# Placement of the bias-row transpose in the TensorE opening sequence of the fused GNN and MoE kernel

A Trainium2 kernel in raw Bass, reviewed for correctness before it was run.

## The reference

~~~python
import numpy as np
import jax
import jax.numpy as jnp
def _softmax(x, axis=-1):
    return jax.nn.softmax(x, axis=axis)
def _gelu(x):
    return jax.nn.gelu(x, approximate=True)
def _silu(x):
    return jax.nn.silu(x)
def _sigmoid(x):
    return jax.nn.sigmoid(x)
def _layernorm(x, axis=-1, eps=1e-05):
    m = jnp.mean(x, axis=axis, keepdims=True)
    v = jnp.var(x, axis=axis, keepdims=True)
    return (x - m) / jnp.sqrt(v + eps)
def _scatter_add(tgt, idx, src, axis=0):
    return tgt.at[idx].add(src)
def _segment_sum(src, seg, n):
    return jax.ops.segment_sum(src, seg, n)
kernel_name = 'mk_gnn_ffn_d1_gnn_r8_2809fb'
def setup_inputs(seed: int=0):
    np.random.seed(seed)
    _w = jnp.asarray
    def _rec_inputs():
        import jax
        import jax.numpy as jnp
        _gk = jax.random.key(seed)
        x = -0.0005963 + 1.001 * jax.random.normal(jax.random.fold_in(_gk, 1), (384, 1024), jnp.float32)
        src = jax.random.randint(jax.random.fold_in(_gk, 2), (6144,), 0, 384, jnp.int32)
        dst = jax.random.randint(jax.random.fold_in(_gk, 3), (6144,), 0, 384, jnp.int32)
        _o = jnp.argsort(dst, stable=True)
        src = src[_o]
        dst = dst[_o]
        edge_type_5 = jax.random.randint(jax.random.fold_in(_gk, 12), (6144,), 0, 5, jnp.int32)
        return (x, src, dst, edge_type_5)
    x, src, dst, edge_type_5 = _rec_inputs()
    def _L0_gnn_setup():
        import jax, jax.numpy as jnp
        import numpy as np
        N = 384
        E = 12288
        IN_F = 1024
        OUT_F = 1024
        H = 16
        D = OUT_F // H
        NUM_ETYPES = 4
        def _build_mask(edge_index, edge_type, edge_type_weights, dtype):
            src, dst = (edge_index[0], edge_index[1])
            w = jax.nn.softplus(edge_type_weights)
            mask = jnp.full((N, N), -jnp.inf, dtype=dtype)
            mask = mask.at[src, dst].set(w[edge_type - 1])
            diag = jnp.diagonal(mask)
            idx = jnp.arange(N)
            mask = mask.at[idx, idx].set(jnp.where(jnp.isneginf(diag), w[3], diag))
            return mask
        key = jax.random.key(seed)
        ks = jax.random.split(key, 20)
        p = lambda k, shape: jax.random.normal(k, shape, dtype=jnp.float32) * 0.02
        return {'x': jax.random.normal(ks[0], (N, IN_F), dtype=jnp.float32), 'edge_index': jax.random.randint(ks[1], (2, E), 0, N), 'edge_type': jax.random.randint(ks[2], (E,), 1, NUM_ETYPES + 1), 'edge_type_weights': jnp.ones((NUM_ETYPES,), jnp.float32) + 0.1 * jax.random.normal(ks[3], (NUM_ETYPES,), dtype=jnp.float32), 'wq': p(ks[4], (OUT_F, IN_F)), 'bq': p(ks[5], (OUT_F,)), 'wk': p(ks[6], (OUT_F, IN_F)), 'bk': p(ks[7], (OUT_F,)), 'wv': p(ks[8], (OUT_F, IN_F)), 'bv': p(ks[9], (OUT_F,)), 'wiq': p(ks[10], (OUT_F, OUT_F)), 'biq': p(ks[11], (OUT_F,)), 'wik': p(ks[12], (OUT_F, OUT_F)), 'bik': p(ks[13], (OUT_F,)), 'wiv': p(ks[14], (OUT_F, OUT_F)), 'biv': p(ks[15], (OUT_F,)), 'wo': p(ks[16], (OUT_F, OUT_F)), 'bo': p(ks[17], (OUT_F,))}
    _L0_gnn_all = _L0_gnn_setup()
    _L0_gnn_in = {k: v for k, v in _L0_gnn_all.items() if k in ('edge_type_weights', 'wq', 'bq', 'wk', 'bk', 'wv', 'bv', 'wiq', 'biq', 'wik', 'bik', 'wiv', 'biv', 'wo', 'bo')}
    del _L0_gnn_all
    def _L0_ffn_setup():
        import jax, jax.numpy as jnp
        import numpy as np
        B, S, D = (2, 256, 1024)
        E, H, K = (8, 704, 2)
        N_RESERVED = 4
        key = jax.random.key(seed)
        ks = jax.random.split(key, 5)
        scale = 0.02
        x = jax.random.normal(ks[0], (B, S, D), dtype=jnp.float32)
        gate_w = jax.random.normal(ks[1], (E, D), dtype=jnp.float32) * scale
        w1 = jax.random.normal(ks[2], (E, D, H), dtype=jnp.float32) * scale
        w3 = jax.random.normal(ks[3], (E, D, H), dtype=jnp.float32) * scale
        w2 = jax.random.normal(ks[4], (E, H, D), dtype=jnp.float32) * scale
        return {'x': x, 'gate_w': gate_w, 'w1': w1, 'w2': w2, 'w3': w3}
    _L0_ffn_all = _L0_ffn_setup()
    _L0_ffn_in = {k: v for k, v in _L0_ffn_all.items() if k in ('gate_w', 'w1', 'w2', 'w3')}
    del _L0_ffn_all
    return {'x': x, 'src': src, 'dst': dst, 'edge_type_5': edge_type_5, 'L0_gnn_edge_type_weights': _L0_gnn_in['edge_type_weights'], 'L0_gnn_wq': _L0_gnn_in['wq'], 'L0_gnn_bq': _L0_gnn_in['bq'], 'L0_gnn_wk': _L0_gnn_in['wk'], 'L0_gnn_bk': _L0_gnn_in['bk'], 'L0_gnn_wv': _L0_gnn_in['wv'], 'L0_gnn_bv': _L0_gnn_in['bv'], 'L0_gnn_wiq': _L0_gnn_in['wiq'], 'L0_gnn_biq': _L0_gnn_in['biq'], 'L0_gnn_wik': _L0_gnn_in['wik'], 'L0_gnn_bik': _L0_gnn_in['bik'], 'L0_gnn_wiv': _L0_gnn_in['wiv'], 'L0_gnn_biv': _L0_gnn_in['biv'], 'L0_gnn_wo': _L0_gnn_in['wo'], 'L0_gnn_bo': _L0_gnn_in['bo'], 'L0_ffn_gate_w': _L0_ffn_in['gate_w'], 'L0_ffn_w1': _L0_ffn_in['w1'], 'L0_ffn_w2': _L0_ffn_in['w2'], 'L0_ffn_w3': _L0_ffn_in['w3']}
def reference(x, src, dst, edge_type_5, L0_gnn_edge_type_weights, L0_gnn_wq, L0_gnn_bq, L0_gnn_wk, L0_gnn_bk, L0_gnn_wv, L0_gnn_bv, L0_gnn_wiq, L0_gnn_biq, L0_gnn_wik, L0_gnn_bik, L0_gnn_wiv, L0_gnn_biv, L0_gnn_wo, L0_gnn_bo, L0_ffn_gate_w, L0_ffn_w1, L0_ffn_w2, L0_ffn_w3):
    import jax
    import jax.numpy as jnp
    def _L0_gnn_ref(x, edge_index, edge_type, edge_type_weights, wq, bq, wk, bk, wv, bv, wiq, biq, wik, bik, wiv, biv, wo, bo):
        import jax, jax.numpy as jnp
        import numpy as np
        N = 384
        E = 12288
        IN_F = 1024
        OUT_F = 1024
        H = 16
        D = OUT_F // H
        NUM_ETYPES = 4
        def _build_mask(edge_index, edge_type, edge_type_weights, dtype):
            src, dst = (edge_index[0], edge_index[1])
            w = jax.nn.softplus(edge_type_weights)
            mask = jnp.full((N, N), -jnp.inf, dtype=dtype)
            mask = mask.at[src, dst].set(w[edge_type - 1])
            diag = jnp.diagonal(mask)
            idx = jnp.arange(N)
            mask = mask.at[idx, idx].set(jnp.where(jnp.isneginf(diag), w[3], diag))
            return mask
        q = x @ wq.T + bq
        k = x @ wk.T + bk
        v = x @ wv.T + bv
        q2 = (q @ wiq.T + biq).reshape(N, H, D).transpose(1, 0, 2)
        k2 = (k @ wik.T + bik).reshape(N, H, D).transpose(1, 0, 2)
        v2 = (v @ wiv.T + biv).reshape(N, H, D).transpose(1, 0, 2)
        mask = _build_mask(edge_index, edge_type, edge_type_weights, x.dtype)
        scale = 1.0 / np.sqrt(D).astype(np.float32)
        scores = jnp.einsum('hnd,hmd->hnm', q2, k2) * scale + mask[None]
        attn = jax.nn.softmax(scores, axis=-1)
        out = jnp.einsum('hnm,hmd->hnd', attn, v2)
        out = out.transpose(1, 0, 2).reshape(N, OUT_F)
        return out @ wo.T + bo
    def _L0_ffn_ref(x, gate_w, w1, w2, w3):
        import jax, jax.numpy as jnp
        import numpy as np
        B, S, D = (2, 256, 1024)
        E, H, K = (8, 704, 2)
        N_RESERVED = 4
        b, s, d = x.shape
        T = b * s
        xf = x.reshape(T, d)
        logits = xf @ gate_w.T
        expert_ids = jnp.arange(E)
        logits = jnp.where(expert_ids[None, :] >= E - N_RESERVED, -jnp.inf, logits)
        weights = jax.nn.softmax(logits, axis=-1)
        top_w, top_idx = jax.lax.top_k(weights, K)
        top_w = top_w / jnp.sum(top_w, axis=-1, keepdims=True)
        cw = jnp.zeros((T, E), dtype=x.dtype).at[jnp.arange(T)[:, None], top_idx].add(top_w)
        h = jax.nn.silu(jnp.einsum('td,edh->teh', xf, w1)) * jnp.einsum('td,edh->teh', xf, w3)
        y = jnp.einsum('teh,ehd->ted', h, w2)
        out = jnp.einsum('te,ted->td', cw, y)
        return out.reshape(b, s, d)
    edge_index = jnp.stack([src, dst])
    x = x + _L0_gnn_ref(_layernorm(x, axis=-1), edge_index, edge_type_5, L0_gnn_edge_type_weights, L0_gnn_wq, L0_gnn_bq, L0_gnn_wk, L0_gnn_bk, L0_gnn_wv, L0_gnn_bv, L0_gnn_wiq, L0_gnn_biq, L0_gnn_wik, L0_gnn_bik, L0_gnn_wiv, L0_gnn_biv, L0_gnn_wo, L0_gnn_bo)
    x = x + _L0_ffn_ref(_layernorm(x, axis=-1)[None], L0_ffn_gate_w, L0_ffn_w1, L0_ffn_w2, L0_ffn_w3)[0]
    return x
_drawn_inputs = setup_inputs
def setup_inputs(seed=0):
    import zlib
    import numpy as np
    out = dict(_drawn_inputs(seed))
    spreads = {}
    factors = {'L0_gnn_edge_type_weights': 22.16,
     'L0_gnn_wq': 4.69,
     'L0_gnn_bq': 8.0,
     'L0_gnn_wk': 4.993,
     'L0_gnn_bk': 64.0,
     'L0_gnn_bv': 5.794,
     'L0_gnn_wiq': 4.964,
     'L0_gnn_biq': 8.0,
     'L0_gnn_wik': 4.603,
     'L0_gnn_bik': 64.0,
     'L0_gnn_biv': 4.081,
     'L0_gnn_bo': 2.73}
    for name, (base, spread) in spreads.items():
        noise = np.random.default_rng([zlib.crc32(name.encode()), seed]).standard_normal(out[name].shape)
        drawn = base * np.exp(spread * noise) if base else spread * noise
        out[name] = jnp.asarray(drawn.astype(out[name].dtype))
    for name, factor in factors.items():
        out[name] = (out[name] * factor).astype(out[name].dtype)
    return out
~~~

## The kernel before

This version passed the check below.

Parts that the change does not touch are left out, as marked.

~~~python
from contextlib import ExitStack
import concourse.bass as bass
from concourse import mybir
P = 128
F32 = mybir.dt.float32
F16 = mybir.dt.float16
BF16 = mybir.dt.bfloat16
I32 = mybir.dt.int32
ALU = mybir.AluOpType
ACT = mybir.ActivationFunctionType
AX = mybir.AxisListType
ds = bass.ds
W_SCALE = 64.0
W_BACK = 1.0 / W_SCALE
ABSENT = 1.0e30
EPS = 1e-5
SLOTS = 6
def gnn_moe_kernel(nc, x_d, src_d, dst_d, etype_d, etw_d, wq, bq, wk, bk, wv, bv, wiq, biq,
                   wik, bik, wiv, biv, wo, bo, gate_w, w1, w2, w3, out_d):
    N, D = x_d.shape
    T = N // P
    KD = D // P
    E = src_d.shape[0]
    NB = E // P
    DH = 64
    NE = 4
    HID = w1.shape[2]
    FULL = HID // P
    HALF = HID - FULL * P
    NS = NE * HID // P
# ... lines 31 to 33 left out
    with ExitStack() as ctx:
        def sb(name, shape, dt=F32):
            return ctx.enter_context(nc.sbuf_tensor(name, shape, dt))
        def sem(name):
            return ctx.enter_context(nc.semaphore(name))
        bank = [ctx.enter_context(nc.psum_tensor(f"bank{i}", [P, 512], F32)) for i in range(8)]
        turn_bank = bank[0:2]
        acc_bank = bank[2:4]
        score_bank = bank[4:6]
        t3_bank = bank[6]
# ... lines 44 to 59 left out
        biasq = sb("biasq", [P, KD])
        bias_rows = sb("bias_rows", [7 * KD, P])
        masked = [sb(f"masked{b}", [P, N]) for b in range(2)]
        probs = [sb(f"probs{b}", [P, N]) for b in range(2)]
# ... lines 64 to 73 left out
        mhalf = sb("mhalf", [P, T])
        ident = sb("ident", [P, P])
        upper = sb("upper", [P, P])
        iota_i = sb("iota_i", [P, N], I32)
# ... lines 78 to 93 left out
        OH = 4
# ... lines 95 to 127 left out
        edges_in = sem("edges_in")
        bias_in = sem("bias_in")
        bias_turned = sem("bias_turned")
        bias_ready = sem("bias_ready")
        etw_in = sem("etw_in")
# ... lines 133 to 195 left out
        WARM_UP = 24
        U_INNER = 3 * KD
        U_OUT = 6 * KD
        U_ALL = 7 * KD
        C_LN = 2 * T
        def c_base(r):
            return C_LN + 6 + 8 * (r - 2)
        C_OUT = c_base(9) + 2
# ... lines 204 to 211 left out
            if isinstance(r, int) and r == 9:
                return ["P5", "O"]
            return ["V", "P5", "P0", "O", "P1", "P2", "P3", "P4"]
        def turn_parity(what, first, r=None):
            return turn_order(first, r).index(what) % 2
        def f_w1(s):
            return 3 * s - 1 if not (isinstance(s, int) and s == 0) else 0
        def f_w3(s):
            return f_w1(s) + 1
        def f_w2(s):
            return 3 * s + (2 if isinstance(s, int) and s == NS - 1 else 4)
        w1_slot = [0, 3]
        w2_slot = [5, 2]
        def slot_count(slot, nth):
            return 16 * (nth + (11 if slot < 2 else 10))
        def w1_landed(s_half, par, w):
            return slot_count(w1_slot[par] + w, s_half + 1)
        def w2_landed(s_half, par):
            return slot_count(w2_slot[par], s_half + 1)
        inner = [(wiq, "q"), (wik, "k"), (wiv, "v")]
        rows = lambda w: w.rearrange("(r p) i -> r p i", p=P)
        @block.sync
        def _(sp):
            for t in range(T):
                sp.dma_start(x[:, t, :], x_d[P * t:P * (t + 1), :]).then_inc(x_in[t], 16)
            outer = [(w, i) for w in (wq, wk, wv) for i in range(2)]
            inner_w = [(w, i) for i in range(2) for w, _ in inner]
            for k, (w, i) in enumerate(outer):
                sp.dma_start(raw[k][:], rows(w)[i]).then_inc(raw_in[k], 16)
            def round_(it, blocks, base):
                for k, (w, i) in enumerate(blocks):
                    sp.wait_ge(w_turned, 12 * it + (2 * k - 10))
                    sp.dma_start(raw[k][:], rows(w)[base + i]).then_inc(raw_in[k], 16)
            with sp.Fori(1, 4) as it:
                round_(it, outer, 2 * it)
            with sp.Fori(4, 8) as it:
                round_(it, inner_w, 2 * it - 8)
            round_(8, [(wo, i) for i in range(6)], 0)
            round_(9, [(wo, i) for i in range(2)], 6)
            def load13(slot, w, e, col):
                dst = raw[slot][:].rearrange("p (k c) -> p k c", k=KD)
                sp.dma_start(dst, w[e].rearrange("(k p) c -> p k c", p=P)[:, :, ds(col, P)]
                             ).then_inc(raw_in[slot], 16)
            for s in range(2):
                for w, slot in ((w1, w1_slot[s]), (w3, w1_slot[s] + 1)):
                    sp.wait_ge(w_turned, 2 * (U_OUT + (6 if slot < 2 else 0) + slot) + 2)
                    dst = raw[slot][:].rearrange("p (k c) -> p k c", k=KD)
                    for half, e, col in ((0, 2 * s, HID - HALF), (1, 2 * s + 1, 0)):
                        sp.dma_start(dst[:, :, HALF * half:HALF * (half + 1)],
                                     w[e].rearrange("(k p) c -> p k c", p=P)[:, :, col:col + HALF]
                                     ).then_inc(raw_in[slot], 16)
            sp.wait_ge(w_turned, 2 * (U_OUT + 5) + 2)
            for half, row in ((0, HID - HALF), (1, 0)):
                sp.dma_start(raw[5][HALF * half:HALF * (half + 1), :], w2[half, row:row + HALF, :]
                             ).then_inc(raw_in[5], 16)
            def step_loads(i, e, first):
                par = e % 2
                s = 4 * i + (2 + e)
                col = P * i + (HALF if par else 0)
                for j, w in enumerate((w1, w3)):
                    sp.wait_ge(f_lo, f_w1(s - 2) + j + 1)
                    load13(w1_slot[par] + j, w, e, col)
                slot = w2_slot[1 - par]
                if first and e == 0:
                    sp.wait_ge(w_turned, 2 * (U_OUT + slot) + 2)
                    for half, row in ((0, HID - HALF), (1, 0)):
                        sp.dma_start(raw[slot][HALF * half:HALF * (half + 1), :],
                                     w2[2 + half, row:row + HALF, :]).then_inc(raw_in[slot], 16)
                    return
                pe_, pi = (NE - 1, i - 1) if e == 0 else (e - 1, i)
                row = P * pi + (HALF if pe_ % 2 else 0)
                sp.wait_ge(f_lo, f_w2(s - 3) + 1)
                sp.dma_start(raw[slot][:], w2[pe_][ds(row, P), :]
                             ).then_inc(raw_in[slot], 16)
            for e in range(NE):
                step_loads(0, e, True)
            with sp.Fori(1, FULL) as i:
                for e in range(NE):
                    step_loads(i, e, False)
            sp.wait_ge(f_lo, f_w2(NS - 3) + 1)
            sp.dma_start(raw[w2_slot[1]][:], w2[NE - 1, HID - P:HID, :]).then_inc(raw_in[w2_slot[1]], 16)
            for t in range(T):
                sp.wait_ge(res_ready, 2 * t + 2)
                sp.dma_start(out_d[P * t:P * (t + 1), :], res[:, t, :]).then_inc(out_done, 16)
            sp.wait_ge(out_done, 16 * T)
        @block.gpsimd
        def _(pool):
            steps = [0]
            def link(ins):
                steps[0] += 1
                ins.then_inc(pool_step, 1)
                pool.wait_ge(pool_step, steps[0])
            pool.memset(ident[:], 0.0)
            link(pool.memset(mhalf[:], -0.5))
            pool.affine_select(out=ident[:], in_=ident[:], compare_op=ALU.not_equal, fill=1.0, base=0,
                               pattern=[[-1, P]], channel_multiplier=1).then_inc(ident_ready, 1)
            pool.memset(upper[:], 1.0)
            pool.memset(before[:], 1.0)
            pool.memset(after[:], 1.0)
            pool.iota(batch_i[:], pattern=[[4, NB]], base=32, channel_multiplier=0)
            link(pool.iota(iota_i[:], pattern=[[1, N]], base=0, channel_multiplier=0))
            def rstd_of(t, step, count):
                pool.wait_ge(step, count)
                pool.tensor_tensor(rstd[:, t:t + 1], veps[:, t:t + 1], mhalf[:, t:t + 1], ALU.pow).then_inc(rstd_made, 1)
            for t in range(T):
                rstd_of(t, norm_step, 4 * t + 4)
            pool.affine_select(out=upper[:], in_=upper[:], compare_op=ALU.is_gt, fill=0.0, base=0,
                               pattern=[[1, P]], channel_multiplier=-1)
            pool.affine_select(out=before[:], in_=before[:], compare_op=ALU.is_gt, fill=0.0, base=0,
                               pattern=[[1, NE], [-1, NE]], channel_multiplier=0)
            pool.affine_select(out=after[:], in_=after[:], compare_op=ALU.is_gt, fill=0.0, base=0,
                               pattern=[[-1, NE], [1, NE]], channel_multiplier=0)
            pool.tensor_copy(batch_e[:], batch_i[:]).then_inc(consts, 1)
            pool.wait_ge(edge_step, 1)
            for n in range(NB // 4):
                pool.tensor_copy(keyb[:, 4 * n:4 * n + 4, :],
                                 edge[:, 3, 4 * n:4 * n + 4].unsqueeze(2).to_broadcast([P, 4, P])
                                 ).then_inc(keyb_ready, 1)
            link(pool.memset(diag_col[:], 0.0))
            pool.affine_select(out=diag_col[:], in_=diag_col[:], compare_op=ALU.not_equal, fill=1.0, base=0,
                               pattern=[[-P, T], [1, N]], channel_multiplier=-1)
            pool.tensor_copy(iota[:], iota_i[:])
            pool.tensor_scalar(diag_w[:], ident[:], 2.0 ** (30 - 127), None, ALU.mult).then_inc(consts, 1)
            for t in range(T):
                pool.wait_ge(types_ready, t + 1)
                for k in range(4):
                    ins = pool.tensor_tensor(negmask[:, t, :], negmask[:, t, :], type_part[:, t, k, :], ALU.add)
                    if k < 3:
                        link(ins)
                ins.then_inc(mask_ready, 1)
            for t in range(T):
                rstd_of(t, norm2_step, KD * T + 2 * (t + 1))
            pool.wait_ge(route_step, 11)
            for e in range(NE):
                ins = pool.tensor_copy(cwx[e], cw[:, :, e].unsqueeze(2).to_broadcast([P, T, P]))
            ins.then_inc(cwx_ready, 1)
        @block.tensor
        def _(pe):
            def turn3(c, out_bank_, srcs):
                for j in range(3):
                    mm = pe.transpose(out_bank_[:, P * j:P * (j + 1)], srcs(j), ident[:])
                mm.then_inc(t3_turned, 1)
            def layer_norm_turns(c0, t):
                pe.wait_ge(xn_ready, (T if c0 else 0) + t + 1)
                for c in (2 * t, 2 * t + 1):
                    if c0 + c >= 4:
                        pe.wait_ge(t3_split, c0 + c - 3)
                    for j in range(4):
                        k = 4 * (c % 2) + j
                        mm = pe.transpose(ln_bank[c % 4][:, P * j:P * (j + 1)], xn[:, t, P * k:P * (k + 1)], ident[:])
                    mm.then_inc(t3_turned, 1)
            def turn_w(it, k, first=False):
                pe.wait_ge(raw_in[k], 16 * (it + 1))
                for half in range(2):
                    if not first:
                        pe.wait_ge(w_lo, 12 * it + (2 * k - 1 + half))
                    for j in range(4):
                        kk = 4 * half + j
                        mm = pe.transpose(turn_bank[half][:, P * j:P * (j + 1)],
                                          raw[k][:, P * kk:P * (kk + 1)], ident[:])
                    mm.then_inc(w_turned, 1)
            def turn_next(it, k):
                turn_w(it if k < 5 else it + 1, (k + 1) % 6)
            def w_ready(it, k):
                pe.wait_ge(w_lo, 12 * it + (2 * k + 2))
            def product(acc, w, act, ks, last):
                for k in ks:
                    for wi, ai in ((0, 0), (0, 1), (1, 0)):
                        mm = pe.matmul(acc, w[wi][:, k, :], act[ai][:, k, :],
                                       start=(k == 0 and wi == 0 and ai == 0),
                                       stop=(k == KD - 1 and wi == 1))
                if last:
                    mm.then_inc(mm_done, 1)
            def key_turns(n):
                pe.wait_ge(keyb_ready, n + 1)
                if n >= 2:
                    pe.wait_ge(keys_compared, n - 1)
                for j in range(4):
                    mm = pe.transpose(score_bank[n % 2][:, P * j:P * (j + 1)], keyb[:, 4 * n + j, :], ident[:])
                mm.then_inc(keys_turned, 1)
            def diagonal(start):
                for t in range(T):
                    mm = pe.matmul(edge_bank[t][:, 0:N], diag_w[:], diag_col[:, t, :], start=start, stop=not start)
                if not start:
                    mm.then_inc(edges_summed, 1)
            def add_batch(it, n):
                pe.wait_ge(oh_ready, 16 * it + (n - 15))
                for t in range(T):
                    mm = pe.matmul(edge_bank[t][:, 0:N], oh_src[n % OH][:, P * t:P * (t + 1)], oh_dst[n % OH][:],
                                   start=False, stop=False)
                mm.then_inc(oh_used, 1)
            pe.wait_ge(ident_ready, 1)
            for _ in range(WARM_UP):
                pe.transpose(turn_bank[1][:, 0:P], ident[:], ident[:])
            layer_norm_turns(0, 0)
            turn_w(0, 0, first=True)
            pe.wait_ge(edges_f_ready, 1)
            for j in range(4):
                mm = pe.transpose(acc_bank[1][:, 64 * j:64 * j + NB], edges_f[:, j, :], ident[0:NB, 0:NB])
            mm.then_inc(edges_turned, 1)
            pe.wait_ge(bias_in, 16 * 7)
            pe.transpose(acc_bank[1][:, 256:256 + 7 * KD], bias_rows[:], ident[0:7 * KD, 0:7 * KD]).then_inc(bias_turned, 1)
            layer_norm_turns(0, 1)
            layer_norm_turns(0, 2)
            w_ready(0, 0)
            for t in range(T):
                pe.wait_ge(t3_split, 2 * (t + 1))
                cols = slice(P * t, P * (t + 1))
                product(acc_bank[0][:, cols], wb[0], [xt[0][:, :, cols], xt[1][:, :, cols]], range(KD), t == T - 1)
                if t == 0:
                    turn_next(0, 0)
            n = 0
            for k in range(1, 6):
                turn_next(0, k)
                w_ready(0, k)
                if k == 1:
                    pe.wait_ge(edge_step, 2)
                    pe.wait_ge(bias_ready, 1)
                else:
                    pe.wait_ge(y_hi, k - 1)
                    pe.wait_ge(y_ready, k - 1)
                product(acc_bank[k % 2][:, 0:N], wb[k % 3], xt, range(KD), True)
                for _ in range(keys_per_unit[k]):
                    key_turns(n)
                    n += 1
            pe.wait_ge(keys_compared, NB // 4)
            pe.wait_ge(consts, 2)
            diagonal(True)
            per_unit = [3, 3, 3, 3, 2, 2]
            with pe.Fori(1, 4) as it:
                n = 0
                for k in range(6):
                    turn_next(it, k)
                    w_ready(it, k)
                    pe.wait_ge(y_hi, 6 * it + (k - 1))
                    pe.wait_ge(y_ready, 6 * it + (k - 1))
                    product(acc_bank[k % 2][:, 0:N], wb[k % 3], xt, range(KD), True)
                    for _ in range(per_unit[k]):
                        add_batch(it, n)
                        n += 1
            diagonal(False)
            def att_step(r, par, k, scores, tail, first):
                a = 6 * r + (k - 6)
                tp = 1 - par
                if scores:
                    hh, t = k // 3, k % 3
                    lo, hi = DH * hh, DH * (hh + 1)
                    if k < 2:
                        pe.wait_ge(y_split, 2 * r + U_INNER)
                    if not (first and k < 2):
                        pe.wait_ge(masked_max, a - 1)
                    for n, (qi, ki) in enumerate(((0, 0), (0, 1), (1, 0))):
                        mm = pe.matmul(score_bank[k % 2][:, 0:N], q2[par][qi][lo:hi, P * t:P * (t + 1)],
                                       k2[par][ki][lo:hi, :], start=(n == 0), stop=(n == 2))
                    mm.then_inc(scored, 1)
                if (k == 0 and tail) or (k > 0 and scores):
                    c = turn_count(r, f"P{(k - 1) % 6}", first)
                    pe.wait_ge(prob_ready, a)
                    pe.wait_ge(t3_split, c)
                    turn3(c, t3_bank, lambda j: probs[(k - 1) % 2][:, P * j:P * (j + 1)])
                if (k < 2 and tail) or (k >= 2 and scores):
                    kk = (k - 2) % 6
                    vb = v2[tp if k < 2 else par]
                    hh = kk // 3
                    c = turn_count(r, f"P{kk}", first) if k >= 2 else None
                    if k >= 2:
                        pe.wait_ge(t3_split, c + 1)
                    elif k == 1:
                        pe.wait_ge(t3_split, turn_count(r, "P5", False) + 1)
                    else:
                        pe.wait_ge(t3_split, c_base(r))
                    if not (first and k == 2):
                        pe.wait_ge(att_ready, a - 2)
                    n = 0
                    for j in range(T):
                        for pi, vi in ((0, 0), (0, 1), (1, 0)):
                            mm = pe.matmul(pv_bank[:, 0:DH], pt[k % 2][pi][:, j, :],
                                           vb[vi][:, j, DH * hh:DH * (hh + 1)], start=(n == 0), stop=(n == 8))
                            n += 1
                    mm.then_inc(pv_done, 1)
            def value_turn(r, first):
                c = turn_count(r, "V", first)
                pe.wait_ge(y_ready, 3 * r + U_INNER)
                pe.wait_ge(t3_split, c)
                turn3(c, t3_bank, lambda j: yv[:, P * j:P * (j + 1)])
            def output_turn(r, tp):
                c = turn_count(r, "O", False)
                pe.wait_ge(att_ready, 6 * r - 6)
                pe.wait_ge(t3_split, c)
                turn3(c, t3_bank, lambda j: att[tp][:, j, :])
            def inner_phase(r, it, i, first, att_on, tail):
                for m, n in enumerate("qkv"):
                    k6 = 3 * i + m
                    turn_next(it, k6)
                    w_ready(it, k6)
                    if first:
                        pe.wait_ge(y_split, U_INNER - 4 + 2 * m)
                    pe.wait_ge(y_ready, 6 * it + (k6 - 1))
                    pe.wait_ge(y_hi, 2 * r + (U_INNER + (m == 2)) if not (first and m == 0) else U_INNER - 1)
                    acc = acc_bank[(i + m) % 2][:, 0:N]
                    product(acc, wb[m], proj[n], range(0, 1), False)
                    if m == 0 and att_on:
                        value_turn(r, not tail)
                    if m == 1 and tail:
                        output_turn(r, i)
                    product(acc, wb[m], proj[n], range(1, 3), False)
                    if att_on:
                        att_step(r, 1 - i, 2 * m, True, tail, not tail)
                    product(acc, wb[m], proj[n], range(3, 6), False)
                    if att_on:
                        att_step(r, 1 - i, 2 * m + 1, True, tail, not tail)
                    product(acc, wb[m], proj[n], range(6, KD), True)
            inner_phase(0, 4, 0, True, False, False)
            pe.wait_ge(types_ready, T)
            inner_phase(1, 4, 1, False, True, False)
            with pe.Fori(5, 8) as it:
                for i in range(2):
                    inner_phase(2 * it + (i - 8), it, i, False, True, True)
            def early(r, ks):
                product(acc_bank[r][:, 0:N], wb[r], ot, ks, False)
            turn_next(8, 0)
            w_ready(8, 0)
            pe.wait_ge(y_ready, U_OUT)
            value_turn(8, False)
            for k in range(6):
                if k == 2:
                    output_turn(8, 0)
                early(0, [k])
                att_step(8, 1, k, True, True, False)
            w_ready(8, 1)
            early(1, [0])
            att_step(9, 0, 0, False, True, False)
            early(1, [1, 2])
            att_step(9, 0, 1, False, True, False)
            early(1, [3, 4, 5])
            output_turn(9, 1)
            def out_turn(r):
                c = C_OUT + r
                pe.wait_ge(y_ready, U_OUT + r + 1)
                pe.wait_ge(t3_split, c)
                turn3(c, t3_bank, lambda j: ybuf[r % 2][:, P * j:P * (j + 1)])
            pe.wait_ge(t3_split, C_OUT)
            for r in range(KD):
                u = U_OUT + r
                if 1 <= r < KD - 1:
                    turn_w((u + 1) // 6, (u + 1) % 6)
                if r >= 2:
                    w_ready(u // 6, u % 6)
                    pe.wait_ge(y_ready, u - 1)
                acc = acc_bank[u % 2][:, 0:N]
                if r >= 2:
                    product(acc, wb[u % 3], ot, range(3), False)
                if r >= 1:
                    out_turn(r - 1)
                product(acc, wb[u % 3], ot, range(3 if r >= 2 else 6, KD), True)
            pe.wait_ge(gate_in, 16)
            pe.wait_ge(y_ready, U_ALL)
            for k in range(KD):
                mm = pe.transpose(acc_bank[1][:, NE * k:NE * (k + 1)], gate_n[:, P * k:P * (k + 1)], ident[0:NE, 0:NE])
            mm.then_inc(gate_turned, 1)
            out_turn(KD - 1)
            for t in range(T):
                layer_norm_turns(C_LN2, t)
            pe.wait_ge(t3_split, C_LN2 + C_LN)
            pe.wait_ge(gate_split, 1)
            for t in range(T):
                n = 0
                for k in range(KD):
                    for xi, gi in ((0, 0), (0, 1), (1, 0)):
                        mm = pe.matmul(acc_bank[1][:, 64 + NE * t:64 + NE * (t + 1)], xt[xi][:, k, P * t:P * (t + 1)],
                                       gt[gi][:, k, :], start=(n == 0), stop=(n == 3 * KD - 1))
                        n += 1
            mm.then_inc(logits_done, 1)
            def up(s, which):
                pe.wait_ge(f_lo, f_w1(s) + which + 1)
                if not (isinstance(s, int) and s == 0):
                    pe.wait_ge(gated, 2 * s - 1 + which)
                w = wb[which]
                for k in range(KD):
                    for wi, ai in ((0, 0), (0, 1), (1, 0)):
                        mm = pe.matmul(bank[which][:, 0:N], w[wi][:, k, :], xt[ai][:, k, :],
                                       start=(k == 0 and wi == 0 and ai == 0), stop=(k == KD - 1 and wi == 1))
                mm.then_inc(f_used, 1)
            def down(s, par, first=False, last=False):
                pe.wait_ge(f_lo, f_w2(s) + 1)
                pe.wait_ge(hid_split, s + 1)
                w = [wb[2][i][:].rearrange("p k c -> p (k c)") for i in range(2)]
                for t in range(T):
                    for half in range(2):
                        for n, (hi_, wi) in enumerate(((0, 0), (0, 1), (1, 0))):
                            mm = pe.matmul(out_bank[2 * t + half][:], ht[par][hi_][:, P * t:P * (t + 1)],
                                           w[wi][:, 512 * half:512 * (half + 1)],
                                           start=(first and n == 0), stop=(last and n == 2))
                        if last:
                            mm.then_inc(tile_done, 1)
                if not last:
                    mm.then_inc(f_used, 1)
            up(0, 0)
            up(0, 1)
            pe.wait_ge(cwx_ready, 1)
            for e in range(NE):
                for t in range(T):
                    mm = pe.transpose(bank[2 + e][:, P * t:P * (t + 1)], cwx[e][:, t, :], ident[:])
                mm.then_inc(cw_turned, 1)
            up(1, 0)
            up(1, 1)
            pe.wait_ge(cw_ready, NE)
            down(0, 0, first=True)
            with pe.Fori(0, FULL) as i:
                for e in range(NE):
                    s = 4 * i + (2 + e)
                    up(s, 0)
# ... lines 624 to 627 left out
        def _(act):
# ... lines 629 to 632 left out
            for n, b in enumerate((bq, bk, bv, biq, bik, biv, bo)):
                act.dma_start(bias_rows[KD * n:KD * (n + 1), :], b.rearrange("(r p) -> r p", p=P)).then_inc(bias_in, 16)
            def layer_norm_hi(c0, t):
                for c in (2 * t, 2 * t + 1):
# ... lines 637 to 654 left out
            def y_part(it, k, n, b, dst, count, scale):
                act.wait_ge(mm_done, 6 * it + (k + 1))
                act.activation(dst, acc_bank[k % 2][:, 0:N], ACT.Identity, bias=b, scale=scale).then_inc(y_hi, 1)
            act.wait_ge(bias_ready, 1)
            for k in range(6):
# ... lines 660 to 696 left out
            def inner_phase(r, it, i, att_on, tail):
                for m in range(3):
# ... lines 699 to 707 left out
                    if m == 0:
                        y_part(it, k6, 3, biasq[:, ds(r, 1)], q2[i][0][:], None, -0.125 * W_BACK)
                    elif m == 1:
                        y_part(it, k6, 4, bias[:, 4, ds(r, 1)], k2[i][0][:], None, W_BACK)
            inner_phase(0, 4, 0, False, False)
# ... lines 713 to 736 left out
            act.wait_ge(gate_turned, 1)
            act.activation(gt[0][:].rearrange("p k e -> p (k e)"), acc_bank[1][:, 0:NE * KD], ACT.Copy,
                           scale=W_SCALE).then_inc(gate_hi, 1)
            for t in range(T):
# ... lines 741 to 768 left out
        def _(dve):
# ... lines 770 to 824 left out
            dve.wait_ge(edges_turned, 1)
            dve.tensor_copy(edge[:, 3, :], acc_bank[1][:, 192:192 + NB]).then_inc(edge_step, 1)
            layer_norm_lo(0, 0, 2)
            dve.tensor_copy(edge[:, 0:3, :], acc_bank[1][:, 0:192].rearrange("p (j b) -> p j b", j=3)[:, :, 0:NB]
                            ).then_inc(edge_step, 1)
            dve.wait_ge(bias_turned, 1)
            dve.tensor_copy(bias[:].rearrange("p n r -> p (n r)"), acc_bank[1][:, 256:256 + 7 * KD]).then_inc(bias_ready, 1)
            dve.wait_ge(bias_ready, 1)
            link(dve.tensor_scalar(biasq[:], bias[:, 3, :], -0.125, None, ALU.mult), mask_step)
            def y_part(it, k, b, y, scale, hi_count=None):
                if hi_count is None:
                    dve.wait_ge(mm_done, 6 * it + (k + 1))
                else:
                    dve.wait_ge(y_hi, hi_count)
                dve.tensor_scalar(y, acc_bank[k % 2][:, 0:N], scale, b, ALU.mult, ALU.add).then_inc(y_ready, 1)
            def y_lo(u1, hi_count, y, hi_part, lo_part):
                dve.wait_ge(y_ready, u1)
# ... lines 842 to 948 left out
            def inner_phase(r, it, i, att_on, tail):
                for m in range(3):
# ... lines 951 to 962 left out
                    if m == 0:
                        y_part(it, k6, biasq[:, ds(r, 1)], ybuf[0][:], -0.125 * W_BACK, 2 * r + (U_INNER + 1))
                        y_lo(u1, 2 * r + (U_INNER + 1), ybuf[0][:], q2[i][0][:], q2[i][1][:])
                    elif m == 1:
                        y_part(it, k6, bias[:, 4, ds(r, 1)], ybuf[1][:], W_BACK, 2 * r + (U_INNER + 2))
                        y_lo(u1, 2 * r + (U_INNER + 2), ybuf[1][:], k2[i][0][:], k2[i][1][:])
# ... lines 969 to 1013 left out
            dve.wait_ge(gate_hi, 1)
            dve.scalar_tensor_tensor(out=gt[1][:].rearrange("p k e -> p (k e)"), in0=acc_bank[1][:, 0:NE * KD],
                                     scalar=W_SCALE, in1=gt[0][:].rearrange("p k e -> p (k e)"),
                                     op0=ALU.mult, op1=ALU.subtract).then_inc(gate_split, 1)
# ... lines 1018 to 1021 left out
            dve.wait_ge(logits_done, 1)
            logits = acc_bank[1][:, 64:64 + T * NE].rearrange("p (t e) -> p t e", e=NE)
            spread = lambda a: a.unsqueeze(2).to_broadcast([P, T, NE])
            link(dve.tensor_scalar(lg[:], logits, W_BACK, None, ALU.mult), route_step)
# ... lines 1026 to 1085 left out
_INS = ["x", "src", "dst", "edge_type_5", "L0_gnn_edge_type_weights", "L0_gnn_wq", "L0_gnn_bq", "L0_gnn_wk",
# ... lines 1087 to 1089 left out
def kernel(**inputs):
# ... lines 1091 to 1096 left out
    for name in _INS:
        a = _np.ascontiguousarray(inputs[name])
        arrays[f"in_{name}"] = a
        args.append(nc.dram_tensor(f"in_{name}", a.shape, _mybir.dt.from_np(a.dtype), kind="ExternalInput").ap())
    shape = tuple(inputs["x"].shape)
    args.append(nc.dram_tensor("out_0", shape, F32, kind="ExternalOutput").ap())
# ... lines 1103 to 1106 left out
~~~

## The change

The seven bias vectors are loaded as rows and turned once by TensorE into per-partition columns. The change takes that turn, and its wait for seven small DMAs, out of the early layer-norm transposes and issues it after the second tile of the first Q projection. TensorE can then proceed with the remaining layer-norm turns and the first product without stalling on the bias loads. The result is still in place before unit 1 takes over the same PSUM bank.

~~~diff
--- before.py
+++ after.py
@@ -408,10 +408,8 @@
             pe.wait_ge(edges_f_ready, 1)
             for j in range(4):
                 mm = pe.transpose(acc_bank[1][:, 64 * j:64 * j + NB], edges_f[:, j, :], ident[0:NB, 0:NB])
             mm.then_inc(edges_turned, 1)
-            pe.wait_ge(bias_in, 16 * 7)
-            pe.transpose(acc_bank[1][:, 256:256 + 7 * KD], bias_rows[:], ident[0:7 * KD, 0:7 * KD]).then_inc(bias_turned, 1)
             layer_norm_turns(0, 1)
             layer_norm_turns(0, 2)
             w_ready(0, 0)
             for t in range(T):
@@ -419,8 +417,12 @@
                 cols = slice(P * t, P * (t + 1))
                 product(acc_bank[0][:, cols], wb[0], [xt[0][:, :, cols], xt[1][:, :, cols]], range(KD), t == T - 1)
                 if t == 0:
                     turn_next(0, 0)
+                elif t == 1:
+                    pe.wait_ge(bias_in, 16 * 7)
+                    pe.transpose(acc_bank[1][:, 256:256 + 7 * KD], bias_rows[:],
+                                 ident[0:7 * KD, 0:7 * KD]).then_inc(bias_turned, 1)
             n = 0
             for k in range(1, 6):
                 turn_next(0, k)
                 w_ready(0, k)
~~~

## The check

The check is the build for the chip, then a run in the instruction-level simulator with its race detector on. The run must end, and the outputs must be finite and agree with the reference within bounds. The ways it can end:

A. it passes
B. a data race: two accesses to the same memory (SBUF, PSUM or DRAM) that nothing orders, a PSUM bank conflict among them
C. a semaphore race: a wait that different increments can meet, or an increment or clear that is not ordered with a wait and can change what the wait sees
D. deadlock or hang: instructions wait on each other for ever, whether the build finds the cycle, the simulator stops, or the run times out
E. NaN or inf turns up in an output or on the way
F. wrong values: finite, but they differ from the reference by more than the check allows
G. a read of memory that was never written or still holds another tile's data, or an access out of bounds
H. the build refuses the kernel: no space, an operand or instruction that the hardware rules do not allow, or a check of the builder such as low-precision accumulation
I. the chip stops the program with an error

## The review, before the run

**Operands and bank.** The transpose itself is unchanged: `bias_rows` is [56, 128], the identity slice is [56, 56], and the output is `acc_bank[1][:, 256:312]`. The edge turns use columns 0 to 239 of that bank (NB = 48), so no bytes overlap. The accumulations just before and after the new place are in `acc_bank[0]`, a different bank. A transpose into `acc_bank[1]` therefore clears no accumulation bits that matter. Safe.

**Reuse of `acc_bank[1]`.** Unit k = 1 writes this bank only after `pe.wait_ge(edge_step, 2)` and `pe.wait_ge(bias_ready, 1)`. The new transpose precedes both in PE program order, so the bank is drained before reuse. Safe.

**Bank conflict with the DVE edge copies.** No semaphore orders the bias transpose against the DVE edge copies from columns 0 to 239. The version before had the same unordered pair, with the two accesses closer in time, and it passed. This adds little risk.

**Counts.** `bias_in` receives 7 × 16 = 112 and is waited for at 112. `bias_turned` still gets one increment and `bias_ready` one. The number of events is unchanged; only their order on PE moves.

**Order across engines.** This is the place that deserves the least trust. Before, PE issued the bias turn straight after the edge turns. It needed only `bias_in`, a DMA count, and no further DVE work. Now these waits stand in front of it on PE:
- `layer_norm_turns(0, 2)` waits for `t3_split` at 1 and then 2.
- `w_ready(0, 0)` waits for `w_lo >= 2`.
- The t = 0 product waits for `t3_split >= 2`.
- `turn_next(0, 0)` waits for `w_lo` at 1 and 2.
- The t = 1 product waits for `t3_split >= 4`.

The DVE stream is not changed. It runs `wait_ge(edges_turned, 1)`, the first edge copy, `layer_norm_lo(0, 0, 2)`, the second edge copy, and then `dve.wait_ge(bias_turned, 1)`. DVE executes in order, so nothing later in its stream can raise `t3_split` or `w_lo` until PE has turned the biases.

`t3_split` counts chunks, two per token tile and six for the first layer norm. This follows from `pe.wait_ge(t3_split, c0 + c - 3)` and `2 * (t + 1)`. The arguments of `layer_norm_lo(0, 0, 2)` read most naturally as a chunk range, 0 and 1. That matches the old PE order, where only `layer_norm_turns(0, 0)` precedes the edge and bias turns. It also supplies exactly the 2 that `layer_norm_turns(0, 2)` needs.

On that reading `t3_split` stands at 2 when DVE reaches the bias wait. PE turns chunks 4 and 5, runs t = 0, and stops at `t3_split >= 4`. Chunks 2 and 3 would be split by a later DVE call, behind `bias_turned`. PE waits for DVE and DVE waits for PE, so neither can move.

**The escape.** If the last two arguments are token tiles, `t3_split` reaches 4 first and the t = 1 product can run. Then `w_lo` for unit 0 must also be produced before the DVE bias wait. The high halves that feed it must come before ACT's own `act.wait_ge(bias_ready, 1)`. Those lines are not shown. A failure of either condition stops PE even earlier, at `w_ready(0, 0)`.

**Values.** If the program does run, the same biases reach the same columns before any consumer, since ACT's use follows `bias_ready`. No numeric change and no unwritten read follow from the move.

The wait for the biases now sits behind work whose producer appears to be held by those same biases. Matching semaphore counts do not help against a cyclic order.

Chances: A 0.18, B 0.03, C 0.01, D 0.75, E 0.005, F 0.01, G 0.005, H 0.005, I 0.005.

Forecast: D.

## The result

The version failed with a data race.

~~~text
PsumBankConflict: PSUM bank conflict (core 0): PE WRITE(bank3) and the earlier DVE READ(bank3) both use PSUM bank 3, partitions 0-31, and nothing orders them: the earlier instruction is DVE instruction #30 and engine PE is only synchronized with DVE instructions through #26. Two engines may not access one 2048-byte PSUM bank within the same 32-partition quadrant at the same time, reads included and whether or not their bytes overlap (here partitions 0-127 on DVE and 0-127 on PE): the bank is one single-ported RAM per partition and the hardware does not arbitrate. On trn2 the NEFF runs to completion and NRT reports TRAINIUM_NC_ERROR_TYPE_PSUM_COLLISION (NRT_EXEC_COMPLETED_WITH_ERR, code 1004), a colliding read can return corrupted data and a colliding Activation or DVE write is mostly dropped; measured for every pairing of a PE write, an Activation read or write and a DVE read or write in one block, clean across quadrants and across banks. Order the two with a semaphore wait, or put them on different banks. (neuron-cc's scheduler fences such pairs, in a pass concourse does not run; Tile serializes the accesses to each PSUM bank.)
Prior Instruction I-4245 : DVE TensorCopy out=[dt.float32@edge_set:[[192, 128], [1, 144]]] in=[dt.float32@bank3_set:[[512, 128], [64, 3], [1, 48]]]  update:S[edge_step]++1
Current Instruction I-537 :  PE Matmult wait:S[bias_in]>=112 out=[dt.float32@bank3_set+256:[[512, 128], [1, 56]]] in=[dt.float32@ident_set:[[128, 56], [1, 56]], dt.float32@bias_rows_set:[[128, 56], [1, 128]]] start_tensor_calc=True stop_tensor_calc=True is_transpose=True tile_size=(64, 128) tile_position=(0, 0)  update:S[bias_turned]++1
~~~

## The repair

A later version passed the same check. Against the failing version:

~~~diff
--- before.py
+++ after.py
@@ -414,27 +414,26 @@
             w_ready(0, 0)
             for t in range(T):
                 pe.wait_ge(t3_split, 2 * (t + 1))
                 cols = slice(P * t, P * (t + 1))
                 product(acc_bank[0][:, cols], wb[0], [xt[0][:, :, cols], xt[1][:, :, cols]], range(KD), t == T - 1)
                 if t == 0:
                     turn_next(0, 0)
                 elif t == 1:
                     pe.wait_ge(bias_in, 16 * 7)
-                    pe.transpose(acc_bank[1][:, 256:256 + 7 * KD], bias_rows[:],
+                    pe.transpose(pv_bank[:, 0:7 * KD], bias_rows[:],
                                  ident[0:7 * KD, 0:7 * KD]).then_inc(bias_turned, 1)
             n = 0
             for k in range(1, 6):
                 turn_next(0, k)
                 w_ready(0, k)
                 if k == 1:
                     pe.wait_ge(edge_step, 2)
-                    pe.wait_ge(bias_ready, 1)
                 else:
                     pe.wait_ge(y_hi, k - 1)
                     pe.wait_ge(y_ready, k - 1)
                 product(acc_bank[k % 2][:, 0:N], wb[k % 3], xt, range(KD), True)
                 for _ in range(keys_per_unit[k]):
                     key_turns(n)
                     n += 1
             pe.wait_ge(keys_compared, NB // 4)
             pe.wait_ge(consts, 2)
@@ -824,19 +823,19 @@
             normed(1, 2)
             w_part(0, 0)
             layer_norm_lo(0, 0, 1)
             dve.wait_ge(edges_turned, 1)
             dve.tensor_copy(edge[:, 3, :], acc_bank[1][:, 192:192 + NB]).then_inc(edge_step, 1)
             layer_norm_lo(0, 0, 2)
             dve.tensor_copy(edge[:, 0:3, :], acc_bank[1][:, 0:192].rearrange("p (j b) -> p j b", j=3)[:, :, 0:NB]
                             ).then_inc(edge_step, 1)
             dve.wait_ge(bias_turned, 1)
-            dve.tensor_copy(bias[:].rearrange("p n r -> p (n r)"), acc_bank[1][:, 256:256 + 7 * KD]).then_inc(bias_ready, 1)
+            dve.tensor_copy(bias[:].rearrange("p n r -> p (n r)"), pv_bank[:, 0:7 * KD]).then_inc(bias_ready, 1)
             dve.wait_ge(bias_ready, 1)
             link(dve.tensor_scalar(biasq[:], bias[:, 3, :], -0.125, None, ALU.mult), mask_step)
             def y_part(it, k, b, y, scale, hi_count=None):
                 if hi_count is None:
                     dve.wait_ge(mm_done, 6 * it + (k + 1))
                 else:
                     dve.wait_ge(y_hi, hi_count)
                 dve.tensor_scalar(y, acc_bank[k % 2][:, 0:N], scale, b, ALU.mult, ALU.add).then_inc(y_ready, 1)
             def y_lo(u1, hi_count, y, hi_part, lo_part):
~~~

## Which parts matter

Each of these was run through the same check:

- only the part of the repair at lines 423 to 423 (from `pe.transpose(acc_bank[1][:, 256:256 + 7 * KD], bias_rows[:],`) of the failing version: read memory that it had not written, or went out of bounds ("RuntimeError: Attempt to read data for psum tensor bank3 (id: 4) accessed memory that's uninitialized")
- only the part of the repair at lines 431 to 431 (from `pe.wait_ge(bias_ready, 1)`) of the failing version: failed with a data race, as before
- only the part of the repair at lines 833 to 833 (from `dve.tensor_copy(bias[:].rearrange("p n r -> p (n r)"), acc_bank[1][:, `) of the failing version: failed with a data race, as before
- the repair without its part at lines 423 to 423 (from `pe.transpose(acc_bank[1][:, 256:256 + 7 * KD], bias_rows[:],`) of the failing version: failed with a data race, as before
- the repair without its part at lines 431 to 431 (from `pe.wait_ge(bias_ready, 1)`) of the failing version: passed the check
- the repair without its part at lines 833 to 833 (from `dve.tensor_copy(bias[:].rearrange("p n r -> p (n r)"), acc_bank[1][:, `) of the failing version: read memory that it had not written, or went out of bounds ("RuntimeError: Attempt to read data for psum tensor bank3 (id: 4) accessed memory that's uninitialized")

## Why

**The pair.** `acc_bank` is `bank[2:4]`, so `acc_bank[1]` is bank 3. Two DVE copies read the turned edge columns from that bank:
- `dve.tensor_copy(edge[:, 3, :], acc_bank[1][:, 192:192 + NB])`
- `dve.tensor_copy(edge[:, 0:3, :], ...)`, the instruction the tool names as #30

The moved transpose writes `acc_bank[1][:, 256:256 + 7 * KD]`. The columns are disjoint, but both sides use one bank on partitions 0-127, and the rule forbids that where nothing orders the two.

**What PE knows at the new place.** The transpose follows the t = 1 product. The last wait on DVE before it is `pe.wait_ge(t3_split, 2 * (t + 1))`, which is 4 there. `pe.wait_ge(bias_in, 16 * 7)` concerns DMAs only. The wait that would prove the edge copies done, `pe.wait_ge(edge_step, 2)`, comes later, in unit k = 1.

**DVE order.** The repair's context shows `layer_norm_lo(0, 0, 1)`, the first edge copy, `layer_norm_lo(0, 0, 2)`, the second edge copy, then `dve.wait_ge(bias_turned, 1)`. With two `t3_split` increments per tile, the value 4 is reached at the end of `layer_norm_lo(0, 0, 1)`. That fits the tool's numbers: #26 ends that call, #27 is the first copy, #28 and #29 are tile 2, and #30 is the second copy. The body of `layer_norm_lo` is not printed, so this numbering is inferred. By it, the first copy is just as unordered; the message names only the second.

The copy did come first in the simulated run, but only timing put it there.

**Why the old place passed.** There the bias transpose stood before `layer_norm_turns(0, 1)` on PE. DVE reaches the first edge copy only after `layer_norm_lo(0, 0, 1)`, which must use the output of those turns. Matmuls complete in program order, so the bias write was finished before either copy read the bank. This too rests on the unprinted body. The move removed that order and put none in its place.

**No deadlock.** `w_part(0, 0)` and `layer_norm_lo(0, 0, 1)` stand before the bias wait on DVE, so `w_lo` and `t3_split` reach what PE needs. The run got as far as the transpose.

**The repair.** Two lines work together: the transpose now writes `pv_bank[:, 0:7 * KD]`, and the DVE copy reads the biases from there. By the passing run (the definition of `pv_bank` is not printed), the bias write no longer shares a bank with the edge reads, and `bias_turned` still orders write and read in the new bank. This is a cure, since the two accesses no longer contend.

The part runs agree:
- The write line alone leaves DVE reading columns of bank 3 that nothing wrote.
- The read line alone keeps the race.
- The repair without either line fails in the matching way.
- The repair without the deletion of `pe.wait_ge(bias_ready, 1)` passes, so that deletion has nothing to do with the fault. It drops a wait that bank 3 no longer needs.

Another remedy by the code is `pe.wait_ge(edge_step, 2)` before the transpose at its new place. The turns that DVE needs to get there, `layer_norm_turns(0, 2)`, are already issued by then. It could add a stall. Not run.

## On a chip

Yes, whenever the two accesses overlap in time: the page "PSUM — Partial Sum Buffer" of the Trainium skill says that TensorE and VectorE on one bank and quadrant raise `PSUM_COLLISION`, even at disjoint columns, and that colliding reads mostly return wrong data. Here the edge columns read by DVE could be corrupted and the run would end with status 1004. No chip run is shown, so whether the timing would make them overlap is not known.

## The review in hindsight

The review found the faulty pair and then dismissed it: "The version before had the same unordered pair, with the two accesses closer in time, and it passed. This adds little risk." It assumed that nothing ordered the pair in the old version. The old pass was evidence of a hidden order, and part of it was visible. The second edge copy follows `layer_norm_lo(0, 0, 2)` on DVE, and the turns for tile 2 stood after the old bias transpose on PE. After the move that order is gone, and the only printed wait of PE on `edge_step` is in unit k = 1, later than the new place.

A misreading of `layer_norm_lo` fed the deadlock forecast: "The arguments of `layer_norm_lo(0, 0, 2)` read most naturally as a chunk range, 0 and 1." The sibling helpers `layer_norm_turns(c0, t)` and `layer_norm_hi(c0, t)` both end in a tile index, which points to tile 2. The lines that settle it, `w_part(0, 0)` and `layer_norm_lo(0, 0, 1)`, were left out, and the review did name that escape. Its accounts of the column layout, the counts and the reuse by unit 1 hold.

## What to carry to other kernels

When an instruction moves later in one engine's stream, list every access by other engines to its PSUM bank and quadrant, disjoint columns included, and ask which wait, on either engine, still orders each one with the instruction at its new place. An order that came from later work on the same engine can disappear with the move, even though no semaphore count changes. A pass of the old version is a reason to look for the order that protected it, not a licence to treat the pair as harmless. If the tile goes to another bank, move the write and the read together, and make the same list for that bank.
